# A change to a kernel

A Trainium2 kernel in raw Bass. Each change is traced through the code before it is run; then its result is given, and at the end why.

## The inputs

From the reference program:

~~~python
kernel_name = 'mk_adj_preln_d1_adj_256_a09931'
_drawn_inputs = setup_inputs
def setup_inputs(seed: int = 0):
    np.random.seed(seed)
    _w = jnp.asarray
    def _rec_inputs():
        import jax
        import jax.numpy as jnp
        _gk = jax.random.key(seed)
        x = -0.0006008 + 1.001 * jax.random.normal(jax.random.fold_in(_gk, 1), (8192, 256), jnp.float32)
        _a = jax.random.bernoulli(jax.random.fold_in(_gk, 2), 0.000488281, (8192, 8192))
        adj = _a.astype(jnp.int32)
        return x, adj
    x, adj = _rec_inputs()
    def _L0_gnn_setup():
        import jax, jax.numpy as jnp
        import numpy as np
        N, D_IN, D_OUT = (10000, 256, 256)
        key = jax.random.key(seed)
        k1, k2, k3, k4 = jax.random.split(key, 4)
        def xavier(k, shape, gain=1.414):
            fan_in, fan_out = (shape[0], shape[1])
            bound = gain * np.sqrt(6.0 / (fan_in + fan_out))
            return jax.random.uniform(k, shape, jnp.float32, -bound, bound)
        return {'input': jax.random.normal(k1, (N, D_IN), jnp.float32), 'adj': jax.random.randint(k2, (N, N), 0, 2, jnp.int32), 'M': N, 'W': xavier(k3, (D_IN, D_OUT)), 'b': jnp.zeros((D_OUT,), jnp.float32), 'a': xavier(k4, (D_OUT, 1))}
    _L0_gnn_all = _L0_gnn_setup()
    _L0_gnn_in = {k: v for k, v in _L0_gnn_all.items() if k in ('W', 'b', 'a', )}
    del _L0_gnn_all
    return {
        "x": x,
        "adj": adj,
        "L0_gnn_W": _L0_gnn_in["W"],
        "L0_gnn_b": _L0_gnn_in["b"],
        "L0_gnn_a": _L0_gnn_in["a"],
    }
def setup_inputs(seed=0):
    import zlib
    import numpy as np
    out = dict(_drawn_inputs(seed))
    spreads = {'L0_gnn_b': (0.0, 0.547)}
    factors = {}
    for name, (base, spread) in spreads.items():
        noise = np.random.default_rng([zlib.crc32(name.encode()), seed]).standard_normal(out[name].shape)
        drawn = base * np.exp(spread * noise) if base else spread * noise
        out[name] = jnp.asarray(drawn.astype(out[name].dtype))
    for name, factor in factors.items():
        out[name] = (out[name] * factor).astype(out[name].dtype)
    return out
~~~

## The kernel

This version passes the check below. Parts that the changes do not touch are left out, as marked.

~~~python
import concourse.bass as bass
from concourse import mybir
from contextlib import ExitStack
def gnn_layer(nc: bass.Bass, x: bass.AP, adj: bass.AP, W: bass.AP, b: bass.AP, a: bass.AP, out: bass.AP):
    f32, bf16, i32, u32 = mybir.dt.float32, mybir.dt.bfloat16, mybir.dt.int32, mybir.dt.uint32
    ALU, ACT, AX = mybir.AluOpType, mybir.ActivationFunctionType, mybir.AxisListType
    P = 128
    N, D = x.shape
    T = N // P
    DK = D // P
    HALF = N // 2
    NBLK = 8
    BW = N // NBLK
    BANK = 512
    NB = BW // BANK
    NCH = 4
# ... lines 17 to 23 stand in the diff
    NBATCH = T // BATCH
    QUAD = 4
    LAG = 2 * NBATCH
    GB = 8
    EXPMASK, MANT, EBIAS = 0x7F800000, 23, 127
    table = nc.dram_tensor("table", (N, TW), f32, kind="Internal").ap()
    erow = nc.dram_tensor("erow", (T, P), f32, kind="Internal").ap()
    x_b = x.rearrange("(n i p) d -> n p i d", p=P, i=BATCH)
# ... lines 32 to 36 left out
    with ExitStack() as ctx:
        def sb(name, shape, dt):
            return ctx.enter_context(nc.sbuf_tensor(name, shape, dt))
        def ps(name, shape, dt=f32):
            return ctx.enter_context(nc.psum_tensor(name, shape, dt))
        def sem(name):
            return ctx.enter_context(nc.semaphore(name))
        ident = sb("ident", [P, P], f32)
        shifts = sb("shifts", [P, NBLK, P], bf16)
        ones = sb("ones", [P, P], f32)
        base = sb("base", [P, NCH, 8], f32)
        w_sb = sb("w_sb", [P, DK, D], f32)
        bias = sb("bias", [P, D], f32)
# ... lines 50 to 53 left out
        deg = sb("deg", [P, T], f32)
        found = sb("found", [P, T], f32)
        vals = sb("vals", [P, 2, NF], f32)
        pos = sb("pos", [P, NF], u32)
        expo = sb("expo", [P, 2, NF], i32)
        col = sb("col", [P, NF], f32)
        key = sb("key", [P, 2, NF], f32)
# ... lines 61 to 80 stand in the diff
        var = sb("var", [P, BATCH], f32)
        std = sb("std", [P, BATCH], f32)
        rstd = sb("rstd", [P, BATCH], f32)
        nmr = sb("nmr", [P, BATCH], f32)
        h = sb("h", [P, 2, D], f32)
        hT = sb("hT", [P, 2, D], f32)
        zb = sb("zb", [P, 2, D], f32)
        th = sb("th", [P, 2, D], f32)
        junk = sb("junk", [P, D], f32)
        stage = sb("stage", [P, 2, QUAD, TW], f32)
        hsum = sb("hsum", [P, 2, QUAD], f32)
# ... lines 92 to 98 stand in the diff
        tlist = sb("tlist", [1, T], f32)
        tiles = sb("tiles", [1, T], i32)
        nflag = sb("nflag", [1, 1], f32)
# ... lines 102 to 110 stand in the diff
        x_in = [sem(f"x_in{p}") for p in range(2)]
        var_ready = sem("var_ready")
# ... lines 113 to 116 left out
        hT_ready = [sem(f"hT_ready{p}") for p in range(2)]
        z_psum = [sem(f"z_psum{p}") for p in range(2)]
        z_staged = [sem(f"z_staged{p}") for p in range(2)]
# ... lines 120 to 124 left out
        stage_free = [sem(f"stage_free{p}") for p in range(2)]
        adj_in = [[sem(f"adj_in{p}{i}") for i in range(2)] for p in range(2)]
# ... lines 127 to 141 stand in the diff
        list_ready = sem("list_ready")
        et_psum = sem("et_psum")
# ... lines 144 to 148 left out
        g_table = [sem(f"g_table{p}") for p in range(2)]
        g_nmax = sem("g_nmax")
        g_w = sem("g_w")
# ... lines 152 to 156 left out
        g_out = sem("g_out")
        g_stored = sem("g_stored")
# ... lines 159 to 187 stand in the diff
            return (k, 0) if par == 1 else (k - 1, 1)
        @block.sync
        def _(sp):
            sp.dma_start(w_sb[:, :, :], W.rearrange("(k p) d -> p k d", p=P)).then_inc(params_in, 16)
            sp.dma_start(bias[:, :], b.partition_broadcast(P)).then_inc(params_in, 16)
            sp.dma_start(avec[:, :], a.rearrange("d o -> (o d)").partition_broadcast(P)).then_inc(params_in, 16)
            with sp.Fori(0, T // 2) as k:
                for par in range(2):
                    for i in range(2):
                        sp.wait_ge(adj_free[par][i], free(k))
# ... lines 198 to 202 left out
            with sp.If(count > 0):
                for par in range(2):
                    sp.wait_ge(ot_out[par], 16 * (T // 2))
# ... lines 206 to 208 left out
                sp.sem_inc(g_stored, 1)
                with sp.Fori(0, count) as r:
                    tile = sp.value_load(tiles[0:1, bass.ds(r, 1)], min_val=0, max_val=T - 1)
                    sp.wait_ge(g_stored, free(r))
# ... lines 213 to 219 stand in the diff
                    sp.wait_ge(g_ot, r + 1)
                    sp.dma_start(out[bass.ds(tile * P, P), :], ot[:, 0, :]).then_inc(g_out, 16)
                    sp.wait_ge(g_out, 16 * (r + 1))
                    sp.sem_inc(g_stored, 1)
        @block.gpsimd
        def _(pool):
            for q in range(2):
# ... lines 227 to 243 stand in the diff
                                        channel_multiplier=1).then_inc(consts, 1)
            for n in range(NBATCH):
                for q in range(BATCH // QUAD):
                    g = n * (BATCH // QUAD) + q
                    pool.wait_ge(staged, g + 1)
                    pool.dma_start(table_q[g], stage[:, g % 2, :, :]).then_inc(stored, 16)
                    pool.wait_ge(stored, 16 * (g + 1))
                    pool.sem_inc(stage_free[g % 2], 1)
# ... lines 252 to 271 stand in the diff
        @block.scalar
        def _(act):
# ... lines 274 to 281 stand in the diff
                                         accum_out=halfdeg[:, i, bass.ds(2 * k + par, 1)])\
                      .then_inc(adj_free[par][i], 1)
            def relu(d, bp, hf, j):
# ... lines 285 to 291 stand in the diff
                m, u, q = 4 * (4 * d + 2 * bp + hf) + j // 2, j % 2, j // 4
# ... lines 293 to 299 stand in the diff
                act.wait_ge(dotted[u], free(m))
                nc.scalar.activation(th[:, u, :], zb[:, u, :], ACT.Tanh,
                                     accum_out=hsum[:, q, j % 4:j % 4 + 1]).then_inc(th_ready[u], 1)
            for u in range(2):
                act.sem_inc(h_ready[u], 1)
                act.sem_inc(z_staged[u], 1)
                act.sem_inc(th_ready[u], 1)
            with act.Fori(0, NBATCH // 2) as d:
                for bp in range(2):
# ... lines 309 to 311 left out
                    with act.Fori(0, 2) as hf:
                        relu(d, bp, hf, 0)
                        relu(d, bp, hf, 1)
                        for j in range(8):
                            stage_z(d, bp, hf, j)
                            if j + 2 < 8:
                                relu(d, bp, hf, j + 2)
# ... lines 319 to 346 stand in the diff
            count = act.value_load(ntiles[0:1, 0:1], min_val=0, max_val=T)
# ... lines 348 to 367 stand in the diff
                    for j in range(NBLK // 2):
                        for n in range(NB):
                            last = nc.tensor.matmul(packed[par][n][:, :], shifts[:, i * NBLK // 2 + j, :],
                                                    mask[:, par, i, j * BW + n * BANK:j * BW + (n + 1) * BANK],
                                                    start=(i == 0 and j == 0), stop=(i == 1 and j == NBLK // 2 - 1))
                    last.then_inc(mask_free[par][i], 1)
            def turn(d, bp, hf, j):
                m, u = 4 * (4 * d + 2 * bp + hf) + j // 2, j % 2
                pe.wait_ge(h_ready[u], ready(m))
                pe.wait_ge(hT_ready[u], free(m))
                for c in range(DK):
                    last = nc.tensor.transpose(pT[u][:, c * P:(c + 1) * P], h[:, u, c * P:(c + 1) * P], ident[:, :])
                last.then_inc(hT_psum[u], 1)
            def project(d, bp, hf, j):
                m, u = 4 * (4 * d + 2 * bp + hf) + j // 2, j % 2
# ... lines 383 to 389 stand in the diff
                for bp in range(2):
                    with pe.Fori(0, 2) as hf:
# ... lines 392 to 396 left out
                    pack(2 * d + bp, 0)
# ... lines 398 to 417 stand in the diff
                nc.tensor.transpose(pz[0][0:T, 0:P], escores[:, :], ident[:, :]).then_inc(et_psum, 1)
                with pe.Fori(0, count) as r:
# ... lines 420 to 428 stand in the diff
                        return last
                    pe.wait_ge(g_w, r + 1)
                    for q in range(NQ):
                        if q >= 2:
                            pe.wait_ge(g_wT[q % 2], NQ // 2 * r + q // 2)
                        for c in range(4):
                            last = nc.tensor.transpose(packed[q % 2][0][:, c * P:(c + 1) * P],
                                                       g_w_f[:, (4 * q + c) * P:(4 * q + c + 1) * P], ident[:, :])
                        last.then_inc(g_tr[q % 2], 1)
# ... lines 438 to 441 left out
        def _(dve):
            for par in range(2):
                dve.sem_inc(packed_free[par], 1)
# ... lines 445 to 455 stand in the diff
                chunks = [packed[par][c * CW // BANK][:, c * CW % BANK:c * CW % BANK + CW] for c in range(NCH)]
                for c in range(NCH):
                    v.max(out=vals[:, 0, 8 * c:8 * c + 8], in_=chunks[c])
                v.drain()
                for c in range(NCH):
                    last = v.max_index(out=pos[:, 8 * c:8 * c + 8], in_max=vals[:, 0, 8 * c:8 * c + 8],
                                       in_values=chunks[c])
                last.then_inc(packed_free[par], 1)
                v.tensor_single_scalar(expo[:, 0, :], vals[:, 0, :].bitcast(i32), EXPMASK, op=ALU.bitwise_and)
                v.drain()
                v.tensor_tensor(vals[:, 1, :], vals[:, 0, :], expo[:, 0, :].bitcast(f32), op=ALU.subtract)
                v.tensor_tensor(col[:, :], base[:, :, :].rearrange("p c e -> p (c e)"), pos[:, :], op=ALU.subtract)
                v.drain()
                v.tensor_single_scalar(expo[:, :, :], vals[:, :, :].bitcast(i32), MANT, op=ALU.logical_shift_right)
                v.drain()
                for o in range(2):
                    v.scalar_tensor_tensor(key[:, o, :], in0=expo[:, o, :], scalar=-float(BW), in1=col[:, :],
                                           op0=ALU.mult, op1=ALU.add)
                v.drain()
                v.scalar_tensor_tensor(key2[:, :], in0=vals[:, :, :].rearrange("p o f -> p (o f)"), scalar=0.0,
                                       in1=key[:, :, :].rearrange("p o f -> p (o f)"), op0=ALU.is_gt, op1=ALU.mult)
                v.drain()
                v.max(out=top[:, 0:8], in_=key2[:, :])
                v.drain()
                v.match_replace(out=key2[:, :], in_to_replace=top[:, 0:8], in_values=key2[:, :], imm_value=0.0)
                v.drain()
                v.max(out=top[:, 8:16], in_=key2[:, :])
# ... lines 483 to 496 stand in the diff
                dve.wait_ge(th_ready[u], free(m))
                nc.vector.tensor_tensor(zb[:, u, :], stage[:, q, j % 4, 0:D], bias[:, :],
                                        op=ALU.add).then_inc(zb_ready[u], 1)
            def dot_a(d, bp, hf, j):
                m, u, q = 4 * (4 * d + 2 * bp + hf) + j // 2, j % 2, j // 4
                dve.wait_ge(th_ready[u], ready(m))
                nc.vector.scalar_tensor_tensor(junk[:, :], in0=th[:, u, :], scalar=1.0, in1=avec[:, :],
                                               op0=ALU.mult, op1=ALU.mult,
                                               accum_out=escore[:, q, j % 4:j % 4 + 1]).then_inc(dotted[u], 1)
            def scores(d, bp, hf, q):
                nc.vector.drain()
                nc.vector.tensor_scalar(epen[:, q, :], hsum[:, q, :], 0.0, NEG, op0=ALU.is_equal, op1=ALU.mult)
# ... lines 509 to 515 stand in the diff
                    v = nc.vector
# ... lines 517 to 523 stand in the diff
                    v.tensor_tensor(var[:, :], stats[:, :, 2], stats[:, :, 5], op=ALU.add)
                    v.drain()
                    v.scalar_tensor_tensor(mdif[:, :], in0=mdif[:, :], scalar=0.25, in1=mdif[:, :],
                                           op0=ALU.mult, op1=ALU.mult)
                    v.tensor_scalar(var[:, :], var[:, :], 1.0 / D, EPS, op0=ALU.mult, op1=ALU.add)
                    v.drain()
                    v.tensor_tensor(var[:, :], var[:, :], mdif[:, :], op=ALU.add).then_inc(var_ready, 1)
                    dve.wait_ge(std_ready, 2 * d + bp + 1)
                    v.reciprocal(rstd[:, :], std[:, :])
                    v.drain()
                    v.scalar_tensor_tensor(nmr[:, :], in0=msum[:, :], scalar=-0.5, in1=rstd[:, :],
                                           op0=ALU.mult, op1=ALU.mult).then_inc(rstd_ready, 1)
                    with dve.Fori(0, 2) as hf:
                        copy_hT(d, bp, hf, 0)
                        copy_hT(d, bp, hf, 1)
                        for j in range(8):
# ... lines 540 to 543 left out
                            if j % 4 == 3:
# ... lines 545 to 603 stand in the diff
            v.drain()
            for g in range(T // 8):
                v.max(out=tlist[:, 8 * g:8 * g + 8], in_=tkey[:, :])
                v.drain()
                v.match_replace(out=tkey[:, :], in_to_replace=tlist[:, 8 * g:8 * g + 8], in_values=tkey[:, :],
                                imm_value=0.0)
                v.drain()
            v.tensor_scalar(tiles[:, :], tlist[:, :], -1.0, float(T), op0=ALU.mult, op1=ALU.add)
            v.drain().then_inc(list_ready, 1)
            dve.wait_ge(list_ready, 1)
            count = dve.value_load(ntiles[0:1, 0:1], min_val=0, max_val=T)
            with dve.If(count > 0):
                dve.wait_ge(et_psum, 1)
                v.tensor_copy(eT[:, :], pz[0][0:T, 0:P]).then_inc(et_ready, 1)
                with dve.Fori(0, count) as r:
                    dve.wait_ge(g_adj, 16 * (r + 1))
                    v.tensor_scalar(g_mask_f, g_mask_i, 0.0, NEG, op0=ALU.is_le, op1=ALU.mult)
                    v.drain()
# ... lines 622 to 635 stand in the diff
                            dve.wait_ge(g_mm[q % 2], NQ // 2 * r + q // 2)
# ... lines 637 to 643 stand in the diff
    import numpy as _np
# ... lines 645 to 656 left out
~~~

## The check

Each version is built for the chip and then run in the instruction-level simulator with its race detector on. The run must end, and the outputs must be finite and agree with the reference within bounds. A version can fail by a data race, a semaphore race, a deadlock, NaN or inf, wrong values, a read of memory that it has not written, or a refusal by the build. The simulator fills memory that was never written with NaN and refuses most reads of bytes that still belong to an earlier tile.

## Change 1, to the kernel above

~~~diff
--- before.py
+++ after.py
@@ -17,7 +17,11 @@
     CW = BW // NCH
     NF = NCH * 8
     K = 16
-    TW = D + 1
+    NG = 5
+    CAP = NG * P
+    LW = K + 2
+    TW = D + 2
+    ONE, E = D, D + 1
     NEG = -1e30
     EPS = 1e-5
     BATCH = 16
@@ -61,20 +65,35 @@
         key2 = sb("key2", [P, 2 * NF], f32)
         top = sb("top", [P, K], f32)
         junk16 = sb("junk16", [P, K], f32)
-        keys = sb("keys", [P, T, K], f32)
-        slots = sb("slots", [P, 2, K, TW], f32)
-        idx = sb("idx", [P, 2, K], u32)
-        pen = sb("pen", [P, 2, K], f32)
-        sc = sb("sc", [P, 2, K], f32)
-        rmax = sb("rmax", [P, 2, 1], f32)
-        nmax = sb("nmax", [P, 2, 1], f32)
-        wt = sb("wt", [P, 2, K], f32)
-        den = sb("den", [P, 2, 1], f32)
-        dmax = sb("dmax", [P, 2, 1], f32)
-        rden = sb("rden", [P, 2, 1], f32)
-        diag = sb("diag", [P, 2, K, P], f32)
+        lists = sb("lists", [P, T, LW], f32)
+        upto = sb("upto", [P, P], f32)
+        place = sb("place", [P, CAP], f32)
+        nth = sb("nth", [P, NG, K], f32)
+        number = sb("number", [P, P], f32)
+        ends = sb("ends", [P, 1], f32)
+        begun = sb("begun", [P, CAP], f32)
+        band = sb("band", [P, 2, CAP], f32)
+        which = sb("which", [P, 2, NG, K], f32)
+        edge = sb("edge", [P, NG, K], f32)
+        ekey = sb("ekey", [P, NG], f32)
+        idx = sb("idx", [P, 2, NG], u32)
+        owner = sb("owner", [P, 2, NG], f32)
+        slots = sb("slots", [P, 2, NG, TW], f32)
+        back = sb("back", [P, 2, NG, P], f32)
+        pen = sb("pen", [P, K], f32)
+        which_e = sb("which_e", [P, 2, NG, K], f32)
+        sc = sb("sc", [P, K], f32)
+        rmax = sb("rmax", [P, 1], f32)
+        nmax = sb("nmax", [P, 1], f32)
+        arg = sb("arg", [P, NG], f32)
+        wt = sb("wt", [P, 2, NG], f32)
+        wback = sb("wback", [P, 2, NG, P], f32)
+        dmax = sb("dmax", [P, 1], f32)
+        rden = sb("rden", [P, 1], f32)
         xt = sb("xt", [P, 2, D], f32)
         ot = sb("ot", [P, 2, D], f32)
+        xb = sb("xb", [P, 2, BATCH * D], f32)
+        xrows = xb[:, :, :].rearrange("p b (i d) -> p b i d", d=D)
         stats = sb("stats", [P, BATCH, 6], f32)
         msum = sb("msum", [P, BATCH], f32)
         mdif = sb("mdif", [P, BATCH], f32)
@@ -92,7 +111,9 @@
         escore = sb("escore", [P, 2, QUAD], f32)
         epen = sb("epen", [P, 2, QUAD], f32)
         escores = sb("escores", [P, T], f32)
-        lost = sb("lost", [P, T], f32)
+        lost = sb("lost", [P, 2, T], f32)
+        tover = sb("tover", [1, T], f32)
+        den = sb("den", [P, 1], f32)
         tord = sb("tord", [1, T], f32)
         tflag = sb("tflag", [1, T], f32)
         tkey = sb("tkey", [1, T], f32)
@@ -102,9 +123,13 @@
         ntiles = sb("ntiles", [1, 1], i32)
         eT = sb("eT", [T, P], f32)
         packed = [[ps(f"packed{p}{n}", [P, BANK]) for n in range(NB)] for p in range(2)]
-        pT = [ps(f"pT{p}", [P, D]) for p in range(2)]
-        pz = [ps(f"pz{p}", [P, D]) for p in range(2)]
+        pT = [ps(f"pT{p}", [P, BANK]) for p in range(2)]
+        pz = [ps(f"pz{p}", [P, BANK]) for p in range(2)]
         acc = pT
+        found_at = pz[0][:, 0:NG * LW].rearrange("p (g w) -> p g w", w=LW)
+        es = pz[1][:, 0:K]
+        end = pz[1][:, K:K + 1]
+        nmax_at = pz[1][:, 2 * K:2 * K + NG]
         consts = sem("consts")
         gconst = sem("gconst")
         params_in = sem("params_in")
@@ -127,15 +152,24 @@
         adj_free = [[sem(f"adj_free{p}{i}") for i in range(2)] for p in range(2)]
         mask_free = [[sem(f"mask_free{p}{i}") for i in range(2)] for p in range(2)]
         packed_free = [sem(f"packed_free{p}") for p in range(2)]
-        idx_ready = [sem(f"idx_ready{p}") for p in range(2)]
-        gathering = [sem(f"gathering{p}") for p in range(2)]
+        idx_ready = sem("idx_ready")
+        gathering = sem("gathering")
         gathered = [sem(f"gathered{p}") for p in range(2)]
-        sc_ready = [sem(f"sc_ready{p}") for p in range(2)]
-        wt_ready = [sem(f"wt_ready{p}") for p in range(2)]
-        diag_ready = [sem(f"diag_ready{p}") for p in range(2)]
-        acc_ready = [sem(f"acc_ready{p}") for p in range(2)]
+        back_ready = sem("back_ready")
+        which_e_ready = sem("which_e_ready")
+        es_ready = sem("es_ready")
+        nmax_ready = sem("nmax_ready")
+        nmax_at_ready = sem("nmax_at_ready")
+        arg_ready = sem("arg_ready")
+        wt_ready = sem("wt_ready")
+        wback_ready = sem("wback_ready")
+        acc_ready = sem("acc_ready")
+        band_ready = sem("band_ready")
+        found_at_ready = sem("found_at_ready")
+        end_ready = sem("end_ready")
+        end_used = sem("end_used")
         xt_in = [sem(f"xt_in{p}") for p in range(2)]
-        ot_ready = [sem(f"ot_ready{p}") for p in range(2)]
+        ot_ready = sem("ot_ready")
         ot_out = [sem(f"ot_out{p}") for p in range(2)]
         lost_ready = sem("lost_ready")
         lost_psum = sem("lost_psum")
@@ -159,29 +193,37 @@
         g_mask_i = adj_sb[:, 0, :, :].rearrange("p h c -> p (h c)")
         g_mask_f = g_mask_i.bitcast(f32)
         g_w_f = adj_sb[:, 1, :, :].rearrange("p h c -> p (h c)").bitcast(f32)
-        g_tab = [slots[:, p, 0:GB, :] for p in range(2)]
-        g_wTs = [diag[:, p, 0:4, :].rearrange("p k c -> p (k c)") for p in range(2)]
-        NG = T // GB
+        g_tab = [xb[:, p, 0:GB * TW].rearrange("p (i c) -> p i c", c=TW) for p in range(2)]
+        g_wTs = [wback[:, p, 0:4, :].rearrange("p k c -> p (k c)") for p in range(2)]
+        NL = T // GB
         NQ = T // 4
-        NCONST = 5 + NBLK
+        NCONST = 10 + NBLK
         block = ctx.enter_context(nc.Block())
-        def steps(engine, step):
-            step(0, 0, first=True)
-            step(0, 1)
-            step(1, 0)
-            step(1, 1)
-            with engine.Fori(2, (T - LAG) // 2) as k:
+        def steps(engine, step, scans):
+            full = scans // 2
+            for k in range(2):
+                for par in range(2):
+                    step(k, par, first=(k + par == 0))
+            with engine.Fori(2, full) as k:
                 step(k, 0)
                 step(k, 1)
-            with engine.Fori((T - LAG) // 2, T // 2 - 1) as k:
-                step(k, 0, scan_too=False)
-                step(k, 1, scan_too=False)
-            step(T // 2 - 1, 0, scan_too=False)
-            step(T // 2 - 1, 1, scan_too=False, last=True)
+            if scans % 2:
+                step(full, 0)
+                step(full, 1, scanning=False)
+                full += 1
+            with engine.Fori(full, T // 2 - 1) as k:
+                step(k, 0, scanning=False)
+                step(k, 1, scanning=False)
+            step(T // 2 - 1, 0, scanning=False, ahead=1)
+            step(T // 2 - 1, 1, scanning=False, ahead=0)
         def free(m):
             return m + 1
         def ready(m):
             return m + 2
+        def free2(n):
+            return n + 1
+        def ready2(n):
+            return n + 3
         def after(k, par):
             return (k, 1) if par == 0 else (k + 1, 0)
         def before(k, par):
@@ -213,7 +255,7 @@
                     sp.dma_start(g_mask_i, adj[bass.ds(tile * P, P), :]).then_inc(g_adj, 16)
                     sp.dma_start(g_w_f, erow.rearrange("t p -> (t p)").partition_broadcast(P)).then_inc(g_e, 16)
                     sp.dma_start(xt[:, 0, :], x[bass.ds(tile * P, P), :]).then_inc(g_x, 16)
-                    for g in range(NG):
+                    for g in range(NL):
                         if g >= 2:
                             sp.wait_ge(g_mm[1], NQ // 2 * r + g - 1)
                         sp.dma_start(g_tab[g % 2], table_g[g]).then_inc(g_table[g % 2], 16)
@@ -227,17 +269,28 @@
                 pool.sem_inc(stage_free[q], 1)
             nc.gpsimd.memset(ident[:, :], 0.0).then_inc(gconst, 1)
             nc.gpsimd.memset(shifts[:, :, :], 0.0).then_inc(gconst, 1)
-            nc.gpsimd.memset(slots[:, :, :, D:TW], 0.0).then_inc(consts, 1)
             for par in range(2):
-                pool.dma_start(slots[:, par, :, 0:D], x_b[par]).then_inc(x_in[par], 16)
-            nc.gpsimd.memset(ones[:, :], 1.0).then_inc(consts, 1)
+                pool.dma_start(xrows[:, par, :, :], x_b[par]).then_inc(x_in[par], 16)
+            nc.gpsimd.memset(ones[:, :], 1.0).then_inc(gconst, 1)
+            nc.gpsimd.memset(stage[:, :, :, ONE], 1.0).then_inc(consts, 1)
+            nc.gpsimd.memset(slots[:, :, :, :], 0.0).then_inc(consts, 1)
+            nc.gpsimd.iota(lists[:, :, K + 1], pattern=[[0, T]], base=1, channel_multiplier=1,
+                           allow_small_or_imprecise_dtypes=True).then_inc(consts, 1)
+            nc.gpsimd.iota(place[:, :], pattern=[[1, CAP]], base=0, channel_multiplier=0,
+                           allow_small_or_imprecise_dtypes=True).then_inc(consts, 1)
+            nc.gpsimd.iota(nth[:, :, :], pattern=[[P, NG], [-1, K]], base=0, channel_multiplier=1,
+                           allow_small_or_imprecise_dtypes=True).then_inc(consts, 1)
+            nc.gpsimd.iota(number[:, :], pattern=[[1, P]], base=1, channel_multiplier=0,
+                           allow_small_or_imprecise_dtypes=True).then_inc(consts, 1)
             nc.gpsimd.iota(base[:, :, :], pattern=[[-CW, NCH], [0, 8]], base=N + EBIAS * BW,
                            channel_multiplier=0, allow_small_or_imprecise_dtypes=True).then_inc(consts, 1)
             nc.gpsimd.iota(tord[:, :], pattern=[[-1, T]], base=T, channel_multiplier=0,
                            allow_small_or_imprecise_dtypes=True).then_inc(consts, 1)
-            pool.wait_ge(gconst, 2)
+            pool.wait_ge(gconst, 3)
             nc.gpsimd.affine_select(out=ident[:, :], in_=ident[:, :], compare_op=ALU.not_equal, fill=1.0,
                                     base=0, pattern=[[-1, P]], channel_multiplier=1).then_inc(consts, 1)
+            nc.gpsimd.affine_select(out=upto[:, :], in_=ones[:, :], compare_op=ALU.is_ge, fill=0.0,
+                                    base=0, pattern=[[1, P]], channel_multiplier=-1).then_inc(consts, 1)
             for j in range(NBLK):
                 nc.gpsimd.affine_select(out=shifts[:, j, :], in_=shifts[:, j, :], compare_op=ALU.not_equal,
                                         fill=float(2 ** j), base=0, pattern=[[-1, P]],
@@ -252,20 +305,23 @@
                 if n + 2 < NBATCH:
                     for u in range(2):
                         pool.wait_ge(h_ready[u], ready(BATCH // 2 * (n + 1) - 1))
-                    pool.dma_start(slots[:, n % 2, :, 0:D], x_b[n + 2]).then_inc(x_in[n % 2], 16)
+                    pool.dma_start(xrows[:, n % 2, :, :], x_b[n + 2]).then_inc(x_in[n % 2], 16)
             last_row = pool.alloc_register("last_row")
             pool.reg_mov(last_row, N - 1)
             def gather(k, par):
-                pool.wait_ge(idx_ready[par], k + 1)
-                pool.wait_ge(acc_ready[par], free(k))
-                pool.sem_inc(gathering[par], 1)
-                def fetch(s):
+                n = 2 * k + par
+                pool.wait_ge(idx_ready, n + 1)
+                pool.wait_ge(acc_ready, free2(n))
+                pool.sem_inc(gathering, 1)
+                for g in range(NG):
                     pool.indirect_dma_start(
-                        out=slots[:, par, s, :], out_offset=None, in_=table[:, :],
-                        in_offset=bass.IndirectOffsetOnAxis(ap=idx[:, par, s:s + 1], axis=0),
+                        out=slots[:, par, g, :], out_offset=None, in_=table[:, :],
+                        in_offset=bass.IndirectOffsetOnAxis(ap=idx[:, par, g:g + 1], axis=0),
                         bounds_check=last_row, oob_is_err=False).then_inc(gathered[par], 16)
-                for s in range(K):
-                    fetch(s)
+                for g in range(NG):
+                    last = nc.gpsimd.tensor_scalar(back[:, par, g, :], number[:, :], owner[:, par, g:g + 1], None,
+                                                   op0=ALU.is_equal)
+                last.then_inc(back_ready, 1)
             with pool.Fori(0, T // 2) as k:
                 gather(k, 0)
                 gather(k, 1)
@@ -274,8 +330,8 @@
             for par in range(2):
                 for i in range(2):
                     act.sem_inc(adj_free[par][i], 1)
-            def scan(k, par):
-                for i in range(2):
+            def scan(k, par, halves=(0, 1)):
+                for i in halves:
                     act.wait_ge(adj_in[par][i], 16 * (k + 1))
                     act.wait_ge(mask_free[par][i], free(k))
                     nc.scalar.activation(mask[:, par, i, :], adj_sb[:, par, i, :], ACT.Relu,
@@ -285,7 +341,7 @@
                 m, u = 4 * (4 * d + 2 * bp + hf) + j // 2, j % 2
                 act.wait_ge(hT_psum[u], free(m))
                 i = 8 * hf + j
-                nc.scalar.activation(h[:, u, :], slots[:, bp, bass.ds(i, 1), 0:D].rearrange("p o d -> p (o d)"),
+                nc.scalar.activation(h[:, u, :], xrows[:, bp, bass.ds(i, 1), :].rearrange("p o d -> p (o d)"),
                                      ACT.Relu, scale=rstd[:, bass.ds(i, 1)],
                                      bias=nmr[:, bass.ds(i, 1)]).then_inc(h_ready[u], 1)
             def stage_z(d, bp, hf, j):
@@ -293,7 +349,7 @@
                 act.wait_ge(z_psum[u], ready(m))
                 if j % 4 == 0:
                     act.wait_ge(stage_free[q], free(4 * d + 2 * bp + hf))
-                nc.scalar.copy(stage[:, q, j % 4, 0:D], pz[u][:, :]).then_inc(z_staged[u], 1)
+                nc.scalar.copy(stage[:, q, j % 4, 0:D], pz[u][:, 0:D]).then_inc(z_staged[u], 1)
             def tanh(d, bp, hf, j):
                 m, u, q = 4 * (4 * d + 2 * bp + hf) + j // 2, j % 2, j // 4
                 act.wait_ge(zb_ready[u], ready(m))
@@ -319,28 +375,28 @@
                             tanh(d, bp, hf, j)
                     scan(2 * d + bp, 0)
                     scan(2 * d + bp, 1)
-            def exps(k, par):
-                act.wait_ge(sc_ready[par], k + 1)
-                nc.scalar.activation(wt[:, par, :], sc[:, par, :], ACT.Exp, bias=nmax[:, par, :],
-                                     accum_out=den[:, par, :]).then_inc(wt_ready[par], 1)
             def load_x(k, par):
-                act.wait_ge(ot_ready[par], free(k))
+                act.wait_ge(ot_ready, free2(2 * k + par))
                 act.dma_start(xt[:, par, :], x_t[bass.ds(2 * k + par, 1), :, :].rearrange("o p d -> (o p) d"))\
                    .then_inc(xt_in[par], 16)
             def store(k, par):
-                act.wait_ge(ot_ready[par], ready(k))
+                act.wait_ge(ot_ready, ready2(2 * k + par))
                 act.dma_start(out_t[bass.ds(2 * k + par, 1), :, :].rearrange("o p d -> (o p) d"), ot[:, par, :])\
                    .then_inc(ot_out[par], 16)
-            def step(k, par, first=False, scan_too=True, last=False):
-                load_x(k, par)
-                if scan_too:
-                    scan(k + LAG // 2, par)
-                exps(k, par)
+            def step(k, par, first=False, scanning=True, ahead=2):
+                if scanning:
+                    scan(k + LAG // 2 + 1, par, [0])
+                act.wait_ge(arg_ready, 2 * k + par + 1)
+                nc.scalar.activation(wt[:, par, :], arg[:, :], ACT.Exp).then_inc(wt_ready, 1)
+                if scanning:
+                    scan(k + LAG // 2 + 1, par, [1])
                 if not first:
                     store(*before(k, par))
-                if last:
-                    store(k, par)
-            steps(act, step)
+                load_x(k, par)
+            scan(LAG // 2, 0)
+            scan(LAG // 2, 1)
+            steps(act, step, T - LAG - 2)
+            store(T // 2 - 1, 1)
             for par in range(2):
                 act.wait_ge(ot_out[par], 16 * (T // 2))
             act.wait_ge(list_ready, 1)
@@ -348,20 +404,20 @@
             with act.If(count > 0):
                 with act.Fori(0, count) as r:
                     act.wait_ge(g_nmax, r + 1)
-                    nc.scalar.activation(g_w_f, g_w_f, ACT.Exp, bias=nmax[:, 0, :],
-                                         accum_out=den[:, 0, :]).then_inc(g_w, 1)
+                    nc.scalar.activation(g_w_f, g_w_f, ACT.Exp, bias=nmax[:, :],
+                                         accum_out=den[:, :]).then_inc(g_w, 1)
         @block.tensor
         def _(pe):
             for par in range(2):
                 pe.sem_inc(hT_psum[par], 1)
                 pe.sem_inc(z_psum[par], 1)
-                pe.sem_inc(acc_ready[par], 1)
+                pe.sem_inc(acc_ready, 1)
                 for i in range(2):
                     pe.sem_inc(mask_free[par][i], 1)
             pe.wait_ge(consts, NCONST)
             pe.wait_ge(params_in, 48)
-            def pack(k, par):
-                for i in range(2):
+            def pack(k, par, halves=(0, 1)):
+                for i in halves:
                     pe.wait_ge(adj_free[par][i], ready(k))
                     if i == 0:
                         pe.wait_ge(packed_free[par], free(k))
@@ -383,7 +439,7 @@
                 pe.wait_ge(hT_ready[u], ready(m))
                 pe.wait_ge(z_staged[u], free(m))
                 for c in range(DK):
-                    last = nc.tensor.matmul(pz[u][:, :], hT[:, u, c * P:(c + 1) * P], w_sb[:, c, :],
+                    last = nc.tensor.matmul(pz[u][:, 0:D], hT[:, u, c * P:(c + 1) * P], w_sb[:, c, :],
                                             start=(c == 0), stop=(c == DK - 1))
                 last.then_inc(z_psum[u], 1)
             with pe.Fori(0, NBATCH // 2) as d:
@@ -398,20 +454,59 @@
                     pack(2 * d + bp, 1)
             for u in range(2):
                 pe.wait_ge(z_staged[u], ready(T // 2 - 1))
-            def sum_slots(k, par):
-                pe.wait_ge(diag_ready[par], k + 1)
-                pe.wait_ge(ot_ready[par], free(k))
-                for s in range(K):
-                    last = nc.tensor.matmul(acc[par][:, :], diag[:, par, s, :], slots[:, par, s, 0:D],
-                                            start=(s == 0), stop=(s == K - 1))
-                last.then_inc(acc_ready[par], 1)
-            def step(k, par, first=False, scan_too=True, last=False):
-                if scan_too:
-                    pack(k + LAG // 2, par)
-                sum_slots(k, par)
-            steps(pe, step)
+            def prefix(k, par):
+                n = 2 * k + par
+                nc.tensor.matmul(end, upto[:, :], found[:, bass.ds(n, 1)], start=True, stop=True).then_inc(end_ready, 1)
+            def look_up(k, par):
+                n = 2 * k + par
+                pe.wait_ge(band_ready, n + 1)
+                for g in range(NG):
+                    last = nc.tensor.matmul(found_at[:, g, :], band[:, par, g * P:(g + 1) * P],
+                                            lists[:, bass.ds(n, 1), :].rearrange("p o w -> p (o w)"),
+                                            start=True, stop=True)
+                last.then_inc(found_at_ready, 1)
+            def scores_back(k, par):
+                n = 2 * k + par
+                pe.wait_ge(back_ready, n + 1)
+                pe.wait_ge(which_e_ready, n + 1)
+                for g in range(NG):
+                    last = nc.tensor.matmul(es, back[:, par, g, :], which_e[:, par, g, :],
+                                            start=(g == 0), stop=(g == NG - 1))
+                last.then_inc(es_ready, 1)
+            def max_out(k, par):
+                pe.wait_ge(nmax_ready, 2 * k + par + 1)
+                for g in range(NG):
+                    last = nc.tensor.matmul(nmax_at[:, g:g + 1], band[:, par, g * P:(g + 1) * P], nmax[:, :],
+                                            start=True, stop=True)
+                last.then_inc(nmax_at_ready, 1)
+            def sum_edges(k, par):
+                n = 2 * k + par
+                pe.wait_ge(wback_ready, n + 1)
+                pe.wait_ge(ot_ready, free2(n))
+                for g in range(NG):
+                    last = nc.tensor.matmul(acc[par][:, 0:D + 1], wback[:, par, g, :], slots[:, par, g, 0:D + 1],
+                                            start=(g == 0), stop=(g == NG - 1))
+                last.then_inc(acc_ready, 1)
+            def step(k, par, first=False, scanning=True, ahead=2):
+                scores_back(k, par)
+                if ahead == 2:
+                    prefix(k + 1, par)
+                if scanning:
+                    pack(*after(k + LAG // 2, par), [0])
+                max_out(k, par)
+                if scanning:
+                    pack(*after(k + LAG // 2, par), [1])
+                sum_edges(k, par)
+                if ahead == 2:
+                    look_up(k + 1, par)
+            pack(LAG // 2, 0)
+            for par in range(2):
+                prefix(0, par)
+                look_up(0, par)
+            steps(pe, step, T - LAG - 1)
             pe.wait_ge(lost_ready, 1)
-            nc.tensor.matmul(pT[0][:, 0:T], ones[:, :], lost[:, :], start=True, stop=True).then_inc(lost_psum, 1)
+            nc.tensor.matmul(pT[0][:, 0:2 * T], ones[:, :], lost[:, :, :].rearrange("p a t -> p (a t)"),
+                             start=True, stop=True).then_inc(lost_psum, 1)
             pe.wait_ge(list_ready, 1)
             count = pe.value_load(ntiles[0:1, 0:1], min_val=0, max_val=T)
             with pe.If(count > 0):
@@ -420,9 +515,9 @@
                     def products(q):
                         pe.wait_ge(g_wT[q % 2], NQ // 2 * r + q // 2 + 1)
                         g = q // 2
-                        pe.wait_ge(g_table[g % 2], 16 * (NG // 2 * r + g // 2 + 1))
+                        pe.wait_ge(g_table[g % 2], 16 * (NL // 2 * r + g // 2 + 1))
                         for c in range(4):
-                            last = nc.tensor.matmul(acc[0][:, :], g_wTs[q % 2][:, c * P:(c + 1) * P],
+                            last = nc.tensor.matmul(acc[0][:, 0:D], g_wTs[q % 2][:, c * P:(c + 1) * P],
                                                     g_tab[g % 2][:, 4 * (q % 2) + c, 0:D],
                                                     start=(q == 0 and c == 0), stop=(q == NQ - 1 and c == 3))
                         last.then_inc(g_mm[q % 2], 1)
@@ -445,11 +540,11 @@
                 dve.sem_inc(hT_ready[par], 1)
                 dve.sem_inc(zb_ready[par], 1)
                 dve.sem_inc(dotted[par], 1)
-                dve.sem_inc(ot_ready[par], 1)
+                dve.sem_inc(ot_ready, 1)
             dve.wait_ge(consts, NCONST)
             dve.wait_ge(params_in, 48)
+            v = nc.vector
             def scan(k, par):
-                v = nc.vector
                 dve.wait_ge(mask_free[par][1], ready(k))
                 v.tensor_tensor(deg[:, bass.ds(2 * k + par, 1)], halfdeg[:, 0, bass.ds(2 * k + par, 1)],
                                 halfdeg[:, 1, bass.ds(2 * k + par, 1)], op=ALU.add)
@@ -483,14 +578,14 @@
                 v.drain()
                 v.tensor_scalar(junk16[:, :], top[:, :], 0.0, None, op0=ALU.is_gt, op1=ALU.add,
                                 accum_out=found[:, bass.ds(2 * k + par, 1)])
-                v.tensor_scalar(keys[:, bass.ds(2 * k + par, 1), :].rearrange("p o s -> p (o s)"), top[:, :],
+                v.tensor_scalar(lists[:, bass.ds(2 * k + par, 1), 0:K].rearrange("p o s -> p (o s)"), top[:, :],
                                 1.0, None, op0=ALU.mult)
                 v.drain()
             def copy_hT(d, bp, hf, j):
                 m, u = 4 * (4 * d + 2 * bp + hf) + j // 2, j % 2
                 dve.wait_ge(hT_psum[u], ready(m))
                 dve.wait_ge(z_psum[u], free(m))
-                nc.vector.tensor_copy(hT[:, u, :], pT[u][:, :]).then_inc(hT_ready[u], 1)
+                nc.vector.tensor_copy(hT[:, u, :], pT[u][:, 0:D]).then_inc(hT_ready[u], 1)
             def add_bias(d, bp, hf, j):
                 m, u, q = 4 * (4 * d + 2 * bp + hf) + j // 2, j % 2, j // 4
                 dve.wait_ge(z_staged[u], ready(m))
@@ -509,7 +604,7 @@
                 nc.vector.drain()
                 g = 2 * (4 * d + 2 * bp + hf) + q
                 nc.vector.tensor_tensor(escores[:, bass.ds(QUAD * g, QUAD)], escore[:, q, :], epen[:, q, :], op=ALU.add)
-                nc.vector.tensor_tensor(stage[:, q, :, D], escore[:, q, :], epen[:, q, :],
+                nc.vector.tensor_tensor(stage[:, q, :, E], escore[:, q, :], epen[:, q, :],
                                         op=ALU.add).then_inc(staged, 1)
             with dve.Fori(0, NBATCH // 2) as d:
                 for bp in range(2):
@@ -517,7 +612,7 @@
                     with dve.Fori(0, BATCH) as i:
                         dve.wait_ge(x_in[bp], 16 * (d + 1))
                         v.bn_stats(out=stats[:, bass.ds(i, 1), :].rearrange("p o s -> p (o s)"),
-                                   in_=slots[:, bp, bass.ds(i, 1), 0:D].rearrange("p o d -> p (o d)"))
+                                   in_=xrows[:, bp, bass.ds(i, 1), :].rearrange("p o d -> p (o d)"))
                     v.drain()
                     v.tensor_tensor(msum[:, :], stats[:, :, 1], stats[:, :, 4], op=ALU.add)
                     v.tensor_tensor(mdif[:, :], stats[:, :, 1], stats[:, :, 4], op=ALU.subtract)
@@ -545,59 +640,102 @@
                                 scores(d, bp, hf, j // 4)
                     scan(2 * d + bp, 0)
                     scan(2 * d + bp, 1)
-            def issue(k, par):
-                n = 2 * k + par
-                nc.vector.tensor_scalar(idx[:, par, :], keys[:, bass.ds(n, 1), :].rearrange("p o s -> p (o s)"),
-                                        -1.0, float(N), op0=ALU.mult, op1=ALU.add).then_inc(idx_ready[par], 1)
-                nc.vector.tensor_scalar(pen[:, par, :], keys[:, bass.ds(n, 1), :].rearrange("p o s -> p (o s)"),
-                                        0.0, NEG, op0=ALU.is_equal, op1=ALU.mult)
-            def score(k, par):
-                v = nc.vector
-                dve.wait_ge(gathered[par], 16 * K * (k + 1))
-                v.tensor_tensor(sc[:, par, :], slots[:, par, :, D], pen[:, par, :], op=ALU.add)
-                v.drain()
-                v.tensor_reduce(rmax[:, par, :], sc[:, par, :], axis=AX.X, op=ALU.max)
-                v.drain()
-                v.tensor_scalar(nmax[:, par, :], rmax[:, par, :], -1.0, -NEG / 10, op0=ALU.mult, op1=ALU.min)\
-                 .then_inc(sc_ready[par], 1)
-            def spread(k, par):
-                v = nc.vector
-                dve.wait_ge(wt_ready[par], k + 1)
-                v.tensor_tensor(diag[:, par, :, :], ident[:, :].unsqueeze(1).broadcast_to([P, K, P]),
-                                wt[:, par, :].unsqueeze(2).broadcast_to([P, K, P]), op=ALU.mult)\
-                 .then_inc(diag_ready[par], 1)
-                v.tensor_scalar(dmax[:, par, :], den[:, par, :], 1e-30, None, op0=ALU.max)
-                v.drain()
-                v.reciprocal(rden[:, par, :], dmax[:, par, :])
-                v.drain()
+            v = nc.vector
+            def select(k, par):
+                dve.wait_ge(found_at_ready, 2 * k + par + 1)
+                v.tensor_tensor(which[:, par, :, :], nth[:, :, :],
+                                found_at[:, :, K:K + 1].broadcast_to([P, NG, K]), op=ALU.is_equal)
+                v.tensor_copy(owner[:, par, :], found_at[:, :, K + 1])
+                v.drain()
+                v.tensor_tensor(edge[:, :, :], which[:, par, :, :], found_at[:, :, 0:K], op=ALU.mult)
+                v.drain()
+                v.tensor_reduce(ekey[:, :], edge[:, :, :], axis=AX.X, op=ALU.add)
+                v.drain()
+                v.tensor_scalar(idx[:, par, :], ekey[:, :], -1.0, float(N), op0=ALU.mult, op1=ALU.add)\
+                 .then_inc(idx_ready, 1)
+            def score_edges(k, par):
+                n = 2 * k + par
+                dve.wait_ge(gathered[par], 16 * NG * (k + 1))
+                v.tensor_tensor(which_e[:, par, :, :], which[:, par, :, :],
+                                slots[:, par, :, E:E + 1].broadcast_to([P, NG, K]), op=ALU.mult)\
+                 .then_inc(which_e_ready, 1)
+                v.tensor_scalar(pen[:, :], lists[:, bass.ds(n, 1), 0:K].rearrange("p o s -> p (o s)"),
+                                0.0, NEG, op0=ALU.is_equal, op1=ALU.mult)
+                v.drain()
+            def bounds(k, par):
+                n = 2 * k + par
+                dve.wait_ge(end_ready, n + 1)
+                v.tensor_tensor(lists[:, bass.ds(n, 1), K], end, found[:, bass.ds(n, 1)], op=ALU.subtract)
+                v.tensor_copy(ends[:, :], end)
+            def row_max(k, par):
+                dve.wait_ge(es_ready, 2 * k + par + 1)
+                v.tensor_tensor(sc[:, :], es, pen[:, :], op=ALU.add)
+                v.drain()
+                v.tensor_reduce(rmax[:, :], sc[:, :], axis=AX.X, op=ALU.max)
+                v.drain()
+                v.tensor_scalar(nmax[:, :], rmax[:, :], -1.0, -NEG / 10, op0=ALU.mult, op1=ALU.min)\
+                 .then_inc(nmax_ready, 1)
+            def less_max(k, par):
+                dve.wait_ge(nmax_at_ready, 2 * k + par + 1)
+                v.tensor_tensor(arg[:, :], slots[:, par, :, E], nmax_at, op=ALU.add)
+                v.drain()
+                v.tensor_scalar(arg[:, :], arg[:, :], 1.0, None, op0=ALU.min).then_inc(arg_ready, 1)
+            def lay_out(k, par):
+                n = 2 * k + par
+                v.drain()
+                v.tensor_scalar(begun[:, :], place[:, :], lists[:, bass.ds(n, 1), K], None, op0=ALU.is_ge)
+                v.drain()
+                v.scalar_tensor_tensor(band[:, par, :], in0=place[:, :], scalar=ends[:, :], in1=begun[:, :],
+                                       op0=ALU.is_lt, op1=ALU.mult).then_inc(band_ready, 1)
+            def weigh(k, par):
+                dve.wait_ge(wt_ready, 2 * k + par + 1)
+                v.tensor_tensor(wback[:, par, :, :], back[:, par, :, :],
+                                wt[:, par, :].unsqueeze(2).broadcast_to([P, NG, P]), op=ALU.mult)\
+                 .then_inc(wback_ready, 1)
             def finish(k, par):
-                dve.wait_ge(acc_ready[par], ready(k))
+                n = 2 * k + par
+                dve.wait_ge(acc_ready, ready2(n))
+                v.tensor_scalar(dmax[:, :], acc[par][:, D:D + 1], 1e-30, None, op0=ALU.max)
+                v.drain()
+                v.reciprocal(rden[:, :], dmax[:, :])
+                v.drain()
                 dve.wait_ge(xt_in[par], 16 * (k + 1))
                 if not (isinstance(k, int) and k == 0):
                     dve.wait_ge(ot_out[par], 16 * k)
-                nc.vector.scalar_tensor_tensor(ot[:, par, :], in0=acc[par][:, :], scalar=rden[:, par, :],
-                                               in1=xt[:, par, :], op0=ALU.mult, op1=ALU.add)\
-                  .then_inc(ot_ready[par], 1)
-            def step(k, par, first=False, scan_too=True, last=False):
-                if first:
-                    issue(k, par)
-                if not last:
-                    issue(*after(k, par))
-                if scan_too:
+                v.scalar_tensor_tensor(ot[:, par, :], in0=acc[par][:, 0:D], scalar=rden[:, :],
+                                       in1=xt[:, par, :], op0=ALU.mult, op1=ALU.add).then_inc(ot_ready, 1)
+            def step(k, par, first=False, scanning=True, ahead=2):
+                if ahead >= 1:
+                    select(*after(k, par))
+                score_edges(k, par)
+                if scanning:
                     scan(k + LAG // 2, par)
-                score(k, par)
+                if ahead == 2:
+                    bounds(k + 1, par)
+                row_max(k, par)
                 if not first:
                     finish(*before(k, par))
-                spread(k, par)
-                if last:
-                    finish(k, par)
-            steps(dve, step)
-            v = nc.vector
+                less_max(k, par)
+                if ahead == 2:
+                    lay_out(k + 1, par)
+                weigh(k, par)
+            for par in range(2):
+                bounds(0, par)
+                lay_out(0, par)
+                if par == 0:
+                    select(0, 0)
+            steps(dve, step, T - LAG)
+            finish(T // 2 - 1, 1)
             v.drain()
-            v.tensor_tensor(lost[:, :], deg[:, :], found[:, :], op=ALU.subtract).then_inc(lost_ready, 1)
+            v.tensor_copy(lost[:, 1, :], found[:, :])
+            v.tensor_tensor(lost[:, 0, :], deg[:, :], found[:, :], op=ALU.subtract).then_inc(lost_ready, 1)
             dve.wait_ge(lost_psum, 1)
-            v.tensor_scalar(tflag[:, :], pT[0][0:1, 0:T], 0.0, None, op0=ALU.is_gt, op1=ALU.add,
-                            accum_out=nflag[:, :])
+            v.tensor_scalar(tover[:, :], pT[0][0:1, T:2 * T], float(CAP), None, op0=ALU.is_gt)
+            v.drain()
+            v.scalar_tensor_tensor(tflag[:, :], in0=pT[0][0:1, 0:T], scalar=0.0, in1=tover[:, :],
+                                   op0=ALU.is_gt, op1=ALU.max)
+            v.drain()
+            v.tensor_reduce(nflag[:, :], tflag[:, :], axis=AX.X, op=ALU.add)
             v.drain()
             v.tensor_tensor(tkey[:, :], tflag[:, :], tord[:, :], op=ALU.mult)
             v.tensor_copy(ntiles[:, :], nflag[:, :])
@@ -622,14 +760,14 @@
                     dve.wait_ge(g_e, 16 * (r + 1))
                     v.tensor_tensor(g_w_f, g_w_f, g_mask_f, op=ALU.add)
                     v.drain()
-                    v.tensor_reduce(rmax[:, 0, :], g_w_f, axis=AX.X, op=ALU.max)
+                    v.tensor_reduce(rmax[:, :], g_w_f, axis=AX.X, op=ALU.max)
                     v.drain()
-                    v.tensor_scalar(nmax[:, 0, :], rmax[:, 0, :], -1.0, -NEG / 10, op0=ALU.mult, op1=ALU.min)\
+                    v.tensor_scalar(nmax[:, :], rmax[:, :], -1.0, -NEG / 10, op0=ALU.mult, op1=ALU.min)\
                      .then_inc(g_nmax, 1)
                     dve.wait_ge(g_w, r + 1)
-                    v.tensor_scalar(dmax[:, 0, :], den[:, 0, :], 1e-30, None, op0=ALU.max)
+                    v.tensor_scalar(dmax[:, :], den[:, :], 1e-30, None, op0=ALU.max)
                     v.drain()
-                    v.reciprocal(rden[:, 0, :], dmax[:, 0, :])
+                    v.reciprocal(rden[:, :], dmax[:, :])
                     for q in range(NQ):
                         dve.wait_ge(g_tr[q % 2], NQ // 2 * r + q // 2 + 1)
                         if q >= 2:
@@ -637,7 +775,7 @@
                         v.tensor_copy(g_wTs[q % 2], packed[q % 2][0][:, :]).then_inc(g_wT[q % 2], 1)
                     dve.wait_ge(g_mm[1], NQ // 2 * (r + 1))
                     dve.wait_ge(g_x, 16 * (r + 1))
-                    v.scalar_tensor_tensor(ot[:, 0, :], in0=acc[0][:, :], scalar=rden[:, 0, :], in1=xt[:, 0, :],
+                    v.scalar_tensor_tensor(ot[:, 0, :], in0=acc[0][:, 0:D], scalar=rden[:, :], in1=xt[:, 0, :],
                                            op0=ALU.mult, op1=ALU.add).then_inc(g_ot, 1)
 _INS = ['x', 'adj', 'L0_gnn_W', 'L0_gnn_b', 'L0_gnn_a']
 def kernel(**inputs):
~~~

### Trace

1. Hunks in order.
- Constants: NG=5, CAP=640, LW=18, TW=258, ONE=256, E=257.
- SBUF: `keys`, `diag`, the large `slots` go; `lists`, `band`, `which`, `back`, `wback`, small `slots` and `xb` (x batches) come.
- `lost` becomes [P,2,T]; `tover` and a single `den` are added.
- PSUM: `pT`, `pz` become full banks. `found_at` lives in pz[0]; `es`, `end`, `nmax_at` share pz[1].
- Semaphores: per-parity pairs become single counters; new handoffs are added.
- `steps` takes a scan count; `free2`, `ready2` are added. `g_tab` moves to `xb`, `g_wTs` to `wback`; the old NG becomes NL.
- Pool: new constants, five gathers per tile, `back`.
- ACT: half scans, `arg` to `wt`. PE: prefix, look_up, scores_back, max_out, sum_edges. DVE: the matching stages. Tail: overflow flag, fallback indices.

2. Constants. Increments on `consts`: stage, slots, lists, place, nth, number, base, tord, ident, upto = 10, plus 8 shifts = 18 = `10 + NBLK`. `gconst` gets ident, shifts, ones = 3, matching `pool.wait_ge(gconst, 3)` before `upto` reads `ones`. Does Pool read `number` and overwrite `slots` before those writes are complete? Its gather waits `idx_ready`, raised by DVE after `dve.wait_ge(consts, NCONST)`, so both are ordered. The stage memset touches only column 256; ACT writes 0:256 and DVE writes 257. The table DMA follows `staged`, a DVE signal after consts.

3. Space. T=64, with `adj_sb` 65536 bytes and `mask` 32768 inferred from their use. New buffers: lists 4608, place and begun 5120, band, back and wback 15360, slots 10320, xb 32768, the others about 3200: about 71.4 KB. The remaining tensors come to about 35 KB. The sum is about 205 KB against the roughly 208 KiB (212,992 bytes) usable stated on the Trainium skill's SBUF page. The margin is about 8 KB. PSUM: packed 2×2, pT 2, pz 2 = 8 banks exactly.

4. Algebra. `upto[p,i]=1` for i≥p, so `end` is the inclusive prefix of `found`, and `lists[...,K]` is the row's first place. `band[r,place]` is 1 for begin≤place<end. `found_at` therefore returns the owner row's keys, its begin, and row+1. `nth` = 128g+p−s equals begin exactly when s is the place's slot in its row. An unfilled place has found_at=0, so a match needs place = s < 16; a tile has about 512 edges, so places below 16 are filled. Its key is 0, index 8192, skipped by `bounds_check=last_row`; `slots` keeps zeros or an older finite row, and owner 0 makes `back` zero.

5. Values. `es` sums one place per (row, slot). `pen` adds −1e30 at empty slots. `nmax` is capped at 1e29. `arg` is E+nmax, clipped at 1, so even a stale place gives at most e. Column ONE of the gathered row makes `acc[:,D]` the denominator, and `dmax` guards zero. The table's ONE comes from the stage memset, which `scores` no longer overwrites since it writes E.

6. Scan counts. LAG=8. The first phase scans tiles 0–7. ACT does 8 and 9 ahead, then tile n+10 in step n, 54 steps: n=53 gives 63. PE does 8 ahead, then n+9, 55 steps: n=54 gives 63. DVE does n+8, 56 steps: n=55 gives 63. In `steps`, 55 gives full=27, the odd branch runs step(27,0)=54 scanning and 55 not, then 28–30, then 31. All have 64 steps.

7. Prologue. Does PE read `found` for tiles 0 and 1 after DVE wrote it? `pack(4,0)` waits `packed_free[0]` at 5: one initial plus tiles 0,2,4,6. Tile 6's max_index follows the drains ending scans 0 and 1. pz was last read by ACT copies, closed by `z_staged` at 33. prefix(0) gives end_ready 1; bounds and lay_out give band_ready 1; look_up(0) gives found_at_ready 1; select(0) runs. prefix(1) overwrites `end` after band_ready 1, so after its reads. look_up(1) waits band_ready 2, which follows select(0)'s drained reads of `found_at`.

8. Is pz[1] shared by PE and DVE at once? Step n: PE writes `es`, then `end` for n+2 with no wait of its own. DVE's `bounds` waits end_ready n+3, so both writes are over before either read. PE next touches the bank in max_out after nmax_ready n+1, raised after the reads of `end` and `es`. DVE reads `nmax_at` after its signal. The next PE write, scores_back(n+1), waits which_e_ready n+2, issued after less_max's drain. prefix(n+3) follows it in PE order. Each accumulation group finishes before another start in that bank; the Trainium skill's PSUM page says a start clears bits, not data. This closes.

9. pz[0]: look_up(n+2) in PE step n waits band_ready n+3 from lay_out in DVE step n, after select(n+1) read the previous contents. select(n+2) runs in step n+1 after the signal.

10. Reuse of pairs, middle tile n=20.
- gather(20) waits acc_ready 21: two initial plus sums 0–18, so `slots[0]`, `back[0]` are free.
- `idx`, `owner` for 22 are written in DVE step 21, after step 20 waited `gathered` and es_ready, itself after back_ready.
- `gathered` is awaited at 80(k+1), the full total, and the next same-parity gather starts only after sum_edges(20).
- sum_edges(20) waits ot_ready 21: finishes 0–18, so acc[0] has been read.
- finish(20) waits acc_ready 23: sums 0–20.
- band[0] is rewritten by lay_out(22) after nmax_at_ready 21.
- `arg` is rewritten after weigh waited wt_ready; `wback[0]` is rewritten in step 22 after finish(21).

11. Could the cycle stall? In step n, PE pack of n+9 needs ACT halves issued in step n−1 and DVE's scan n+7 of step n−1. DVE's scan n+8 needs PE's second half from step n−1. ACT's first half of n+10 needs pack n+8, from PE step n−1; its exp needs less_max(n), which depends on PE work before sum_edges(n). finish(n−1) needs load_x(n−1) from ACT step n−1 and stores of n−3 issued earlier. store(n−1) follows finish(n−1), which is in DVE order before less_max(n). load_x(n) needs finishes to n−2. No backward edge appears. At n=0 `first` skips finish and store.

12. End. Step 61 does prefix, bounds, lay_out and look_up for 63; step 62 selects 63 only; step 63 has ahead 0. Final counts: acc_ready 66 = ready2(63), then the last finish and store.

13. DVE neighbours. bounds has no drain of its own, but `lay_out` starts with one before using `ends` and column K as scalars. select drains before `edge` and `ekey`. `pen` drains before row_max. No instruction takes two PSUM tensors. Pool reads only SBUF.

14. Tail. `lost[:,1]` and `lost[:,0]` are both written before lost_ready's increment in DVE FIFO order. pT[0][:,0:128] is written after the last finish. `tover` and `tflag` are drained. Fallback: GB·TW=2064 of 4096 in `xb`, four of five blocks in `wback`, 8 loads through NL. CAP 640 lies over five deviations above the mean, so overflow is normally unused. Left-out lines naming old objects cannot be checked.

15. Weighing: no failing access was found. The riskiest new access is `prefix` writing `end` into the bank of `es`, closed by `dve.wait_ge(end_ready, n + 1)` in `bounds` ahead of row_max, and by which_e_ready before the next step. Remaining doubt lies in builder acceptance of the Pool `is_equal` and of register-indexed matmul operands. The forecast is a pass.

Verdict before the run: it passes the check (chance of passing: 83 in 100).

### Result

The version passed the check.

## Why change 1 passed

A near version failed with a data race:

~~~text
RaceCondition: Single-core race (core 0)
READ(pen) without proper synchronization with prior op WRITE(pen) which is DVE instruction #2817, but this READ is only synchronized with DVE instructions through #2816.
Prior Instruction I-3304 : DVE TensorScalarPtr out=[dt.float32@pen_set:[[16, 128], [1, 16]]] in=[dt.float32@lists_set:R[DVE_tmp_3309][[1152, 128], [1, 16]], 0, -1000000000000000000000000000000] op0=AluOpType.is_equal reverse0=False op1=AluOpType.mult reverse1=False apply_transpose=False is_tensor_scalar_addr=False is_scalar_tensor_tensor=False is_tensor_tensor_scan=False negate_second_output=False 
[cut]
~~~

From that version to this one:

~~~diff
--- before.py
+++ after.py
@@ -662,4 +662,5 @@
                 v.tensor_scalar(pen[:, :], lists[:, bass.ds(n, 1), 0:K].rearrange("p o s -> p (o s)"),
                                 0.0, NEG, op0=ALU.is_equal, op1=ALU.mult)
+                v.drain()
             def bounds(k, par):
                 n = 2 * k + par
~~~

The easiest place to break is `pen`: DVE writes it last in `score_edges`, and `row_max` reads it on the same engine. The line that keeps it right is the `v.drain()` after the `pen` write.

In a step without a scan, the only other ordering at hand is DVE's wait on `es_ready` in `row_max` and, through step 61, on `end_ready` in `bounds`. Both chains start at the `which_e` instruction, which carries `.then_inc(which_e_ready, 1)`; PE waits for it and then raises `es_ready` and `end_ready`. The `pen` write comes one instruction later, so neither chain covers it.

The near version's message matches. The unsynchronized prior write is `pen`, DVE #2817, and the read is synchronized only through #2816, likely the `which_e` multiply.

In steps 0 to 55, `scan` runs between write and read and ends in a drain. From step 56 on there is no scan, and `bounds` has no drain. The register in the message's `lists` operand fits the `Fori` steps 56 to 61, though the exact step is not printed.

The deciding rule comes from the message: program order on DVE does not by itself order a write before a later read. The VectorE page of the Trainium skill likewise reports stale reads between two consecutive Vector instructions with no semaphore between them, though there one instruction in between removed them.

The trace in hindsight. The forecast was right. Step 13 decided it with "`pen` drains before row_max", the exact line the near version lacked. It did not say that `es_ready` fails to cover the write or that only steps without a scan depend on the drain, and step 15 ranked the shared pz[1] bank as riskier.

The counts recompute: `NCONST` is 18, the scans are 54, 55 and 56, and the final `acc_ready` is 66.

Step 3 inferred the sizes of `adj_sb` and `mask` from their use, since their declarations are not printed, and step 14 left other left-out lines open. The pass settles the fit in space and the builder's acceptance of the Pool `is_equal` and the register-indexed matmul operands. It does not settle chip behaviour.

To carry over. When a change splits a stage so that a DVE write follows the instruction that signals another engine, check that a drain or a later signal covers that write before DVE reads it. Check it also in the loop phases where an intervening scan with drains is skipped.
